# A change to a kernel

A Trainium2 kernel in raw Bass. Each change is traced through the code before it is run; then its result is given, and at the end why.

## The inputs

From the reference program:

~~~python
kernel_name = 'mk_gnn_preln_d4_gnn_r32_33dd9b'
~~~

The reference program's inputs, by name, type and shape:

~~~text
x: float32 [3125, 64]
src: int32 [103125]
dst: int32 [103125]
edge_attr_16: float32 [103125, 16]
edge_attr_32: float32 [103125, 32]
L0_gnn_W_l: float32 [64, 64]
L0_gnn_b_l: float32 [64]
L0_gnn_W_r: float32 [64, 64]
L0_gnn_W_e: float32 [16, 64]
L0_gnn_b_e: float32 [64]
L1_gnn_W: float32 [64, 64]
L1_gnn_b: float32 [64]
L2_gnn_weights: float32 [3, 64, 64]
L3_gnn_W_f: float32 [160, 64]
L3_gnn_b_f: float32 [64]
L3_gnn_W_s: float32 [160, 64]
L3_gnn_b_s: float32 [64]
L3_gnn_gamma: float32 [64]
L3_gnn_beta: float32 [64]
~~~

## The kernel

This version passes the check below. Parts that the changes do not touch are left out, as marked.

~~~python
import concourse.bass as bass
from concourse import mybir
from concourse.bass import ds
from contextlib import ExitStack
N_NODES = 3125
FEAT = 64
N_EDGES = 103125
P = 128
TILES = -(-N_NODES // P)
NPAD = TILES * P
LAST = N_NODES - (TILES - 1) * P
CHUNKS = -(-N_EDGES // (8 * P)) * 8
PAIRS = CHUNKS // 2
PAIRS_PER_ROW = 4
PAIR_ROWS = PAIRS // PAIRS_PER_ROW
QUADS = CHUNKS // 4
EDGE_F = 32
EDGE_D = 16
LAYERS = 5
# ... lines 20 to 25 stand in the diff
    f32, bf16, i32, i16 = mybir.dt.float32, mybir.dt.bfloat16, mybir.dt.int32, mybir.dt.int16
    ALU, ACT, AX = mybir.AluOpType, mybir.ActivationFunctionType, mybir.AxisListType
    table_p = nc.dram_tensor("table_p", [NPAD, 2 * FEAT], f32, kind="Internal").ap()
    table_q = nc.dram_tensor("table_q", [NPAD, 2 * FEAT], f32, kind="Internal").ap()
    with ExitStack() as ctx:
        def sb(name, shape, dt):
            return ctx.enter_context(nc.sbuf_tensor(name, shape, dt))
        def sem(name):
            return ctx.enter_context(nc.semaphore(name))
        adj = sb("adj", [P, TILES * NPAD], bf16)
        arena = sb("arena", [P, ARENA], bf16)
        A3 = adj[:, :].rearrange("p (k d) -> p k d", k=TILES)
        def views(base, wanted, limit):
            found, at = {}, 0
            for name, words, dt in wanted:
                v = base[:, at:at + 2 * words]
                found[name] = v if dt == bf16 else v.bitcast(dt)
# ... lines 43 to 57 stand in the diff
        xs, hs, ts = (L[k].rearrange("p (t f) -> p t f", f=FEAT) for k in ("x", "h", "t"))
        y12 = L["y12"].rearrange("p (t f) -> p t f", f=2 * FEAT)
        y3 = L["y3"].rearrange("p (t f) -> p t f", f=66)
        t12 = L["t12"].rearrange("p (s n) -> p s n", s=2)
        t3 = L["t3"].rearrange("p (s n) -> p s n", s=2)
        SLOTS = 8
        M = views(adj, [("node_iota", NPAD // 2, i16), ("srcf", CHUNKS, f32), ("src_i", CHUNKS, i32),
                        ("dst_i", CHUNKS, i32), ("oh", SLOTS * NPAD // 2, bf16), ("e_t", 2 * 512, f32),
                        ("gp", 2 * 512, f32), ("gq", 2 * 512, f32), ("z", 2 * 512, f32),
                        ("en", 2 * 256, f32), ("ab", 2 * 256, f32), ("ln", 2 * 256, f32),
                        ("hm", 2 * 256, f32), ("m1", 256, bf16), ("m2", 256, bf16), ("m3", 256, bf16),
                        ("msg", TILES * FEAT, f32), ("pq", 2 * 256, f32), ("zeros", 256, bf16),
# ... lines 70 to 82 stand in the diff
        wlast = sb("wlast", [ECAT, FEAT], f32)
        wpq = sb("wpq", [FEAT, 4 * FEAT], f32)
        bpq = sb("bpq", [1, 4 * FEAT], f32)
# ... lines 86 to 114 stand in the diff
        s_cat = sem("s_cat"); s_catT = sem("s_catT"); s_catS = sem("s_catS"); s_catO = sem("s_catO")
        s_catU = sem("s_catU")
        s_pq = [sem(f"s_pq{b}") for b in range(2)]; s_io3 = sem("s_io3"); s_idx3 = sem("s_idx3"); s_in3 = sem("s_in3")
        s_et = [sem(f"s_et{b}") for b in range(2)]; s_g = [sem(f"s_g{b}") for b in range(2)]
        s_z = sem("s_z"); s_add1 = sem("s_add1"); s_add = sem("s_add"); s_en = sem("s_en"); s_ab = sem("s_ab")
        s_e2 = sem("s_e2"); s_ln = sem("s_ln"); s_one = sem("s_one"); s_rcp = sem("s_rcp"); s_mx = sem("s_mx")
        s_hm = sem("s_hm"); s_m1 = sem("s_m1"); s_r1 = sem("s_r1"); s_m2 = sem("s_m2"); s_m3 = sem("s_m3")
        s_oh3 = sem("s_oh3"); s_sc = sem("s_sc"); s_now = sem("s_now"); s_go = sem("s_go"); s_z3 = sem("s_z3");
# ... lines 123 to 132 stand in the diff
                                   skip_runtime_bounds_check_because="a tile's pairs end at its last pair")
            return ds(c, 1)
        n_weights = 0
        @block.sync
        def _(sp):
            nonlocal n_weights
            sp.dma_start(S["dst_i"], dst_cols).then_inc(s_in, 16)
# ... lines 140 to 151 stand in the diff
            for l, w in enumerate(w_list):
                moves += [(w12[0:64, l, 0:64], w), (w12[64:128, l, 0:64], w), (w3[0:64, l, 0:64], w)]
            moves += [(wroot[:, :], sage_wr), (wlast[0:16, :], sage_we), (wlast[16:17, :], sage_be),
                      (wlast[17:18, :], sage_bl)]
# ... lines 156 to 158 left out
                          (bpq[:, 128 + 64 * k:128 + 64 * (k + 1)], b_row),
                          (wedge[:, 64 * k:64 * (k + 1)], w[128:160, :])]
            for k, v in enumerate((gcn_b, gamma, beta)):
                moves.append((vecs[:, k, :], v.rearrange("o f -> (o f)").partition_broadcast(P)))
# ... lines 163 to 170 stand in the diff
                b = t % 2
                v = M["pq"][:, 256 * b:256 * (b + 1)]
                sp.dma_start(table_p[P * t:P * (t + 1), :], v[:, 0:128]).then_inc(s_pq[b], 16)
                sp.dma_start(table_q[P * t:P * (t + 1), :], v[:, 128:256]).then_inc(s_pq[b], 16)
            sp.dma_start(M["src_i"], src_cols).then_inc(s_in3, 16)
            sp.dma_start(M["dst_i"], dst_cols).then_inc(s_in3, 16)
            with sp.Fori(0, QUADS // 2) as i:
                for b in range(2):
                    sp.wait_ge(s_z, 2 * i + b + 1)
                    sp.dma_start(M["e_t"][0:EDGE_F, 512 * b:512 * (b + 1)],
                                 e32t[:, ds(i * 1024 + 512 * b, 512)]).then_inc(s_et[b], 16)
            sp.wait_ge(s_fin, 1)
            full = (TILES - 1) * P
            sp.dma_start(out[0:full, :].rearrange("(t p) f -> p t f", p=P), xs[:, 0:TILES - 1, :]).then_inc(s_out, 16)
            sp.dma_start(out[full:N_NODES, :], xs[0:LAST, TILES - 1, :]).then_inc(s_out, 16)
            sp.wait_ge(s_out, 32)
# ... lines 187 to 207 stand in the diff
            pool.wait_ge(s_idx3, 1)
            for b in range(2):
                pool.wait_ge(s_pq[b], 32 * ((TILES + 1 - b) // 2))
            with pool.Fori(0, QUADS // 2) as i:
                for b in range(2):
                    pool.wait_ge(s_add, 2 * i + b + 1)
                    now = M["now"][:, 8 * b:8 * b + 8]
                    g.tensor_copy(now[:, 0:4], M["src_i"][:, ds(i * 8 + 4 * b, 4)])
                    g.tensor_copy(now[:, 4:8], M["dst_i"][:, ds(i * 8 + 4 * b, 4)]).then_inc(s_now, 1)
                    pool.wait_ge(s_now, 2 * i + b + 1)
                    pool.sem_inc(s_go, 1)
                    for c in range(4):
                        o = 512 * b + 128 * c
                        g.indirect_dma_start(out=M["gp"][:, o:o + 128], out_offset=None, in_=table_p,
                                             in_offset=bass.IndirectOffsetOnAxis(ap=now[:, c:c + 1], axis=0)
                                             ).then_inc(s_g[b], 16)
                        g.indirect_dma_start(out=M["gq"][:, o:o + 128], out_offset=None, in_=table_q,
                                             in_offset=bass.IndirectOffsetOnAxis(ap=now[:, 4 + c:5 + c], axis=0)
                                             ).then_inc(s_g[b], 16)
        @block.vector
        def _(v):
            dve = nc.vector
            chain = [0]
            def link(ins):
                chain[0] += 1
                ins.then_inc(s_ch, 1)
                v.wait_ge(s_ch, chain[0])
            dve.memset(w12[:], 0.0)
            dve.memset(bpq[:], 0.0)
# ... lines 237 to 332 stand in the diff
            wide = [P, TILES, FEAT]
            def over(s):
                return s.unsqueeze(2).broadcast_to(wide)
            n_std = [0]
            def layernorm_relu():
                link(dve.tensor_reduce(stat[:, 0, :], xs, AX.X, ALU.add))
                link(dve.tensor_scalar(stat[:, 0, :], stat[:, 0, :], -1.0 / FEAT, None, ALU.mult))
                link(dve.tensor_tensor(hs, xs, over(stat[:, 0, :]), ALU.add))
                link(dve.tensor_tensor(ts, hs, hs, ALU.mult))
                link(dve.tensor_reduce(stat[:, 1, :], ts, AX.X, ALU.add))
                dve.tensor_scalar(stat[:, 1, :], stat[:, 1, :], 1.0 / FEAT, 1e-5, ALU.mult, ALU.add).then_inc(s_var, 1)
                n_std[0] += 1
                v.wait_ge(s_std, n_std[0])
                link(dve.reciprocal(stat[:, 2, :], stat[:, 2, :]))
                link(dve.tensor_tensor(hs, hs, over(stat[:, 2, :]), ALU.mult))
                link(dve.tensor_scalar(hs, hs, 0.0, None, ALU.max))
            def split_y(y, l):
                link(dve.tensor_copy(y12[:, :, 0:FEAT], y))
                link(dve.tensor_tensor(ts, y, y12[:, :, 0:FEAT], ALU.subtract))
                link(dve.tensor_copy(y12[:, :, FEAT:2 * FEAT], ts))
                dve.tensor_tensor(y3[:, :, 0:FEAT], ts, y12[:, :, FEAT:2 * FEAT], ALU.subtract).then_inc(s_y, 1)
            link(dve.memset(y3[:, :, FEAT:FEAT + 2], 1.0))
            ps3 = [bank(2), bank(3)]
            po = [bank(4), bank(5)]
            for l in range(LAYERS):
# ... lines 358 to 361 left out
                elif l == 1:
                    link(dve.tensor_tensor(ts, hs, over(scale[:, 1, :]), ALU.mult))
# ... lines 364 to 368 left out
                for g in range(GROUPS):
# ... lines 370 to 377 left out
                    tt = slice(4 * g, 4 * g + n)
# ... lines 379 to 383 left out
                    dve.tensor_tensor(ts[:, tt, :], o[:, 0:n, 0:FEAT], sc.unsqueeze(2).broadcast_to([P, n, FEAT]),
                                      ALU.mult).then_inc(s_used, 1)
                v.wait_ge(s_used, GROUPS * (l + 1) + 2)
                if l == 0:
                    v.wait_ge(s_e16, 16 * TILES)
                    dve.tensor_tensor(ecat[:, :, 0:EDGE_D], ecat[:, :, 0:EDGE_D],
                                      ecat[:, :, EDGE_D:EDGE_D + 1].broadcast_to([P, TILES, EDGE_D]),
                                      ALU.mult).then_inc(s_cat, 1)
                    d24 = adj[:, 0:(TILES - 1) * (NPAD + P)].rearrange("p (k d) -> p k d", k=TILES - 1)[:, :, 0:P]
                    link(dve.tensor_tensor(d24, d24, ident16[:, :].unsqueeze(1).broadcast_to([P, TILES - 1, P]), ALU.add))
                    dl = A3[:, TILES - 1, NPAD - P:NPAD]
                    link(dve.tensor_tensor(dl, dl, ident16[:, :], ALU.add))
                    link(dve.tensor_scalar(scale[:, 2, :], cnt[:, :], 1.0, None, ALU.add))
                    link(dve.reciprocal(scale[:, 2, :], scale[:, 2, :]))
                    dve.tensor_copy(stat[:, 1, :], scale[:, 2, :]).then_inc(s_var, 1)
# ... lines 399 to 402 left out
                    for g in range(GROUPS):
                        n = min(4, TILES - 4 * g)
                        v.wait_ge(s_catO, g + 1)
                        dve.tensor_tensor(xs[:, 4 * g:4 * g + n, :], xs[:, 4 * g:4 * g + n, :],
                                          bank(0, FEAT * n).rearrange("p (t f) -> p t f", f=FEAT),
                                          ALU.add).then_inc(s_catU, 1)
                    v.wait_ge(s_catU, GROUPS)
                elif l == 1:
                    link(dve.tensor_tensor(xs, xs, ts, ALU.add))
                    link(dve.tensor_tensor(xs, xs, vecs[:, 0:1, :].broadcast_to(wide), ALU.add))
                elif l == 4:
                    link(dve.tensor_tensor(xs, xs, ts, ALU.add))
            layernorm_relu()
            v.sem_inc(s_cat, 1)
            for t in range(TILES):
# ... lines 418 to 421 left out
                dve.tensor_copy(M["pq"][:, 256 * b:256 * (b + 1)], bank(b, 256)).then_inc(s_catU, 1)
            v.wait_ge(s_in3, 32)
            v.wait_ge(s_io3, 1)
            link(dve.tensor_copy(M["srcf"], M["src_i"]))
            link(dve.memset(M["zeros"], 0.0))
            link(dve.tensor_scalar(M["dst_i"], M["dst_i"], float(N_NODES - 1), None, ALU.min))
            dve.tensor_scalar(M["src_i"], M["src_i"], float(N_NODES - 1), None, ALU.min).then_inc(s_idx3, 1)
            v.sem_inc(s_add, 2)
            v.wait_ge(s_idx3, 1)
            with v.Fori(0, QUADS // 2) as i:
                for b in range(2):
                    q = i * 2 + b
                    def half(name, lo=0, n=256):
                        return M[name][:, n * b + lo:n * b + lo + n]
                    def one_hot(c):
                        slot = 4 * b + c
                        v.wait_ge(s_sc, i * 8 + (4 * b + c + 1))
                        dve.tensor_scalar(M["oh"][:, slot * NPAD:(slot + 1) * NPAD], M["node_iota"],
                                          M["srcf"][:, ds(i * 8 + 4 * b + c, 1)], None,
                                          ALU.is_equal).then_inc(s_oh3, 1)
# ... lines 442 to 444 left out
                    dve.tensor_tensor(zb, M["gp"][:, 512 * b:512 * (b + 1)], bank(4 + b), ALU.add).then_inc(s_add1, 1)
                    v.wait_ge(s_add1, q + 1)
                    dve.tensor_tensor(zb, zb, M["gq"][:, 512 * b:512 * (b + 1)], ALU.add).then_inc(s_add, 1)
# ... lines 448 to 452 left out
                    dve.tensor_scalar(en, en, 1.0, None, ALU.add).then_inc(s_one, 1)
                    v.wait_ge(s_ln, q + 1)
                    dve.scalar_tensor_tensor(ln, z3[:, :, FEAT:P], 0.0, ln, ALU.max, ALU.add).then_inc(s_mx, 1)
# ... lines 456 to 459 left out
                    dve.tensor_tensor(hm, en, ln, ALU.mult).then_inc(s_hm, 1)
# ... lines 461 to 464 left out
                    v.wait_ge(s_m1, q + 1)
                    dve.tensor_tensor(half("hm"), half("hm"), m1, ALU.subtract).then_inc(s_r1, 1)
                    one_hot(3)
# ... lines 468 to 474 stand in the diff
            link(dve.tensor_scalar(bn[:, 0, :], bank(6, FEAT), -1.0 / N_NODES, None, ALU.mult))
            link(dve.tensor_tensor(msg, msg, bn[:, 0:1, :].broadcast_to(wide), ALU.add))
            dve.tensor_tensor(ts, msg, msg, ALU.mult).then_inc(s_sq, 1)
            v.wait_ge(s_sqs, 1)
            dve.tensor_scalar(bn[:, 1, :], bank(7, FEAT), 1.0 / N_NODES, 1e-5, ALU.mult, ALU.add).then_inc(s_bnv, 1)
            v.wait_ge(s_bns, 1)
            link(dve.reciprocal(bn[:, 2, :], bn[:, 2, :]))
            link(dve.tensor_tensor(bn[:, 2, :], bn[:, 2, :], vecs[:, 1, :], ALU.mult))
            link(dve.tensor_tensor(msg, msg, bn[:, 2:3, :].broadcast_to(wide), ALU.mult))
            link(dve.tensor_tensor(msg, msg, vecs[:, 2:3, :].broadcast_to(wide), ALU.add))
            dve.tensor_tensor(xs, xs, msg, ALU.add).then_inc(s_fin, 1)
        @block.scalar
# ... lines 487 to 498 stand in the diff
                act.wait_ge(s_var, n_var[0])
                a.activation(stat[:, 2, :], stat[:, 1, :], ACT.Sqrt).then_inc(s_std, 1)
            def cat_group(at, with_last):
# ... lines 502 to 504 left out
                if with_last:
                    a.copy(t3[0:ECAT, b, 0:P * n], bank(7)[0:ECAT, 0:P * n])
                a.copy(t12[0:FEAT, b, 0:P * n], bank(6)[0:FEAT, 0:P * n]).then_inc(s_catS, 1)
            for l in range(LAYERS):
                if l < 3:
                    root()
                for g in range(GROUPS):
# ... lines 512 to 516 left out
                    a.copy(t12[:, b, 0:P * n], bank(b, P * n)).then_inc(s_t12, 1)
# ... lines 518 to 525 left out
            with act.Fori(0, QUADS // 2) as i:
                for b in range(2):
# ... lines 528 to 540 left out
                    a.copy(M["m1"][:, 256 * b:256 * (b + 1)], M["hm"][:, 256 * b:256 * (b + 1)]).then_inc(s_m1, 1)
                    act.wait_ge(s_r1, q + 1)
                    a.copy(M["m2"][:, 256 * b:256 * (b + 1)], M["hm"][:, 256 * b:256 * (b + 1)]).then_inc(s_m2, 1)
            act.wait_ge(s_bnv, 1)
            a.activation(bn[:, 2, :], bn[:, 1, :], ACT.Sqrt).then_inc(s_bns, 1)
        @block.tensor
        def _(pe):
# ... lines 548 to 586 stand in the diff
                if G >= 2:
                    pe.wait_ge(s_t12, G - 1)
                    pe.wait_ge(s_t3, G - 1)
                for k in range(TILES):
                    mm(bank(b, n), y12[:, k, :], A3[:, k, 512 * g:512 * g + n], start=(k == 0), stop=(k == TILES - 1))
                for k in range(TILES):
                    last = mm(bank(2 + b)[0:65, 0:n], y3[:, k, 0:65], A3[:, k, 512 * g:512 * g + n],
                              start=(k == 0), stop=(k == TILES - 1))
                last.then_inc(s_agg, 1)
            def project(l, g):
# ... lines 597 to 601 left out
                for i in range(min(4, TILES - 4 * g)):
                    o = ps[:, 512 * (4 + b) + P * i:512 * (4 + b) + P * i + 65]
                    mm(o, t12[:, b, P * i:P * (i + 1)], w12[:, l, :], start=True, stop=False)
                    last = mm(o, t3[0:65, b, P * i:P * (i + 1)], w3[:, l, :], start=False, stop=True)
                last.then_inc(s_proj, 1)
            def cat_group(at, with_last):
                g = at % GROUPS
                n = min(4, TILES - 4 * g)
                for i in range(n):
                    last = nc.tensor.transpose(bank(6)[0:FEAT, P * i:P * (i + 1)], hs[:, 4 * g + i, :], ident[:, :])
                    if with_last:
                        last = nc.tensor.transpose(bank(7)[0:ECAT, P * i:P * (i + 1)], ecat[:, 4 * g + i, :], ident[:, :])
                last.then_inc(s_catT, 1)
                pe.wait_ge(s_catS, at + 1)
            pe.wait_ge(s_w, 16 * n_weights)
            pe.sem_inc(s_used, 2)
            for l in range(LAYERS):
# ... lines 619 to 626 left out
                if l == 0:
                    pe.wait_ge(s_cat, 1)
                    for g in range(GROUPS):
# ... lines 630 to 633 left out
                        for i in range(n):
                            o = bank(0)[:, FEAT * i:FEAT * (i + 1)]
                            mm(o, t12[0:FEAT, b, P * i:P * (i + 1)], wroot[:, :], start=True, stop=False)
                            last = mm(o, t3[0:ECAT, b, P * i:P * (i + 1)], wlast[:, :], start=False, stop=True)
                        last.then_inc(s_catO, 1)
            pe.wait_ge(s_cat, 2)
            for g in range(GROUPS):
                b, n = g % 2, min(4, TILES - 4 * g)
                cat_group(GROUPS + g, False)
                for i in range(n):
# ... lines 644 to 646 left out
                    o = bank(t % 2, 4 * FEAT)
                    mm(o, t12[0:FEAT, b, P * i:P * (i + 1)], wpq[:, :], start=True, stop=False)
                    mm(o, ones[0:1, :], bpq[:, :], start=False, stop=True).then_inc(s_catO, 1)
# ... lines 650 to 653 left out
            pe.sem_inc(s_z, 2)
            pe.sem_inc(s_sc, SLOTS)
            def attributes(q, b, trips):
                pe.wait_ge(s_et[b], trips * 16 + 16)
                pe.wait_ge(s_add, q + 1)
                for c in range(4):
                    last = mm(ps[:, 512 * (4 + b) + P * c:512 * (4 + b) + P * (c + 1)],
                              M["e_t"][0:EDGE_F, 512 * b + P * c:512 * b + P * (c + 1)], wedge[:, :],
                              start=True, stop=True)
                last.then_inc(s_z, 1)
            def scatter(q, b):
                pe.wait_ge(s_m3, q + 1)
                for c in range(4):
                    pe.wait_ge(s_oh3, q * 4 + (c + 1))
                    row0 = (4 * b + c) * NPAD
                    for k in range(TILES):
                        for part in ("m1", "m2", "m3"):
                            last = mm(ps[:, FEAT * k:FEAT * (k + 1)], M["oh"][:, row0 + P * k:row0 + P * (k + 1)],
                                      M[part][:, 256 * b + FEAT * c:256 * b + FEAT * (c + 1)], start=False, stop=False)
                    last.then_inc(s_sc, 1)
# ... lines 674 to 682 left out
            for k in range(4):
                last = mm(ps[:, 512 * k:512 * k + 1], M["zeros"][:, 0:P], M["zeros"][:, 0:1], start=False, stop=True)
            last.then_inc(s_tile, 1)
            msg = M["msg"].rearrange("p (t f) -> p t f", f=FEAT)
            pe.wait_ge(s_msg, 1)
            for t in range(TILES):
                last = mm(bank(6, FEAT), ones[:, :], msg[:, t, :], start=(t == 0), stop=(t == TILES - 1))
            last.then_inc(s_sum, 1)
            pe.wait_ge(s_sq, 1)
            for t in range(TILES):
                rows = P if t < TILES - 1 else LAST
                last = mm(bank(7, FEAT), ones[0:rows, :], ts[0:rows, t, :], start=(t == 0), stop=(t == TILES - 1))
            last.then_inc(s_sqs, 1)
def kernel(x, src, dst, edge_attr_16, edge_attr_32, L0_gnn_W_l, L0_gnn_b_l, L0_gnn_W_r, L0_gnn_W_e, L0_gnn_b_e,
# ... lines 697 to 707 left out
    dst_rows = padded(dst, CHUNKS * P, PAD).reshape(CHUNKS, P)
    row = lambda a: np.asarray(a).reshape(1, FEAT)
# ... lines 710 to 728 left out
~~~

## The check

Each version is built for the chip and then run in the instruction-level simulator with its race detector on. The run must end, and the outputs must be finite and agree with the reference within bounds. A version can fail by a data race, a semaphore race, a deadlock, NaN or inf, wrong values, a read of memory that it has not written, or a refusal by the build. The simulator fills memory that was never written with NaN and refuses most reads of bytes that still belong to an earlier tile.

## Change 1, to the kernel above

~~~diff
--- before.py
+++ after.py
@@ -20,6 +20,9 @@
 GROUPS = -(-TILES // 4)
 ECAT = EDGE_D + 2
 PAD = 4095
+WIN = 32
+WINDOWS = NPAD // WIN
+MOV = TILES * WIN
 ARENA = 18600
 def gnn_program(nc, x, src_cols, dst_cols, dst_rows, e16, e32t, sage_wl, sage_bl, sage_wr, sage_we,
                 sage_be, gcn_w, gcn_b, mean_wt, wf, bf_, ws, bs_, gamma, beta, out):
@@ -43,15 +46,22 @@
                 at += 2 * words
             assert at <= limit, at
             return found
-        B = views(arena, [("node_iota", NPAD // 2, i16), ("srcf", CHUNKS, f32), ("dstf", CHUNKS, f32),
-                          ("oh_src", NPAD, bf16), ("oh_dst", P, bf16), ("later", CHUNKS, f32),
-                          ("flag_ids", CHUNKS * 3 // 2, bf16), ("zeros", 256, bf16)], ARENA)
-        oh_src = B["oh_src"].rearrange("p (s n) -> p s n", s=2)
-        oh_dst = B["oh_dst"].rearrange("p (s n) -> p s n", s=2)
-        flag_ids = B["flag_ids"].rearrange("p (c k) -> p c k", k=3)
-        S = views(adj, [("src_i", CHUNKS, i32), ("dst_i", CHUNKS, i32), ("drow", 2 * 512, i32),
-                        ("ids_i", CHUNKS * 3, i32), ("ids", CHUNKS * 3 // 2, bf16), ("junk", P, bf16),
-                        ("pair_dst", PAIRS_PER_ROW * 256, i32)], TILES * NPAD)
+        B = views(arena, [("iota", MOV // 2, i16), ("key_lo", CHUNKS, f32), ("key_mv", CHUNKS, f32),
+                          ("oh_lo", P, bf16), ("oh_mv", MOV, bf16), ("tmp_i", P, i32), ("bounds", 8, f32),
+                          ("row", 5 * WINDOWS, f32), ("wgrid", 3 * WINDOWS, f32)], ARENA)
+        tmp_i, bounds = B["tmp_i"], B["bounds"]
+        row = B["row"][0:1, :].rearrange("p (k w) -> p k w", k=5)
+        wgrid = B["wgrid"].rearrange("p (k w) -> p k w", k=3)
+        oh_lo = B["oh_lo"].rearrange("p (s n) -> p s n", s=2)
+        oh_mv = B["oh_mv"].rearrange("p (s n) -> p s n", s=2)
+        S = views(adj, [("src_i", CHUNKS, i32), ("dst_i", CHUNKS, i32), ("ka", CHUNKS, i32), ("kb", CHUNKS, i32),
+                        ("pair_dst", PAIRS_PER_ROW * 256, i32), ("dlo", CHUNKS, f32), ("dhi", CHUNKS, i32),
+                        ("oh_dhi", CHUNKS * TILES // 2, bf16), ("oh_dlo", 8 * P // 2, bf16),
+                        ("seen", PAIRS * TILES // 2, bf16), ("seen_at", PAIRS * TILES, f32),
+                        ("rows", TILES * 256, i32), ("pair_no", PAIRS, i32), ("edge_no", 256, i32),
+                        ("node_no", TILES, i32), ("tile_no", TILES, i32), ("win_i", 3 * WINDOWS, i32),
+                        ("hit", PAIRS_PER_ROW * 2 * WINDOWS, f32)], TILES * NPAD)
+        hit = S["hit"].rearrange("p (q a w) -> p q a w", q=PAIRS_PER_ROW, a=2)
         L = views(arena, [("x", TILES * FEAT, f32), ("h", TILES * FEAT, f32), ("t", TILES * FEAT, f32),
                           ("y12", TILES * FEAT, bf16), ("y3", TILES * 33, bf16),
                           ("t12", 1024, f32), ("t3", 1024, f32)], ARENA)
@@ -70,13 +80,14 @@
                         ("now", 16, i32)], TILES * NPAD)
         ident = sb("ident", [P, P], f32)
         ident16 = sb("ident16", [P, P], bf16)
-        after = sb("after", [P, P], f32)
+        zeros = sb("zeros", [P, P], bf16)
         ones = sb("ones", [P, P], f32)
-        last_id = sb("last_id", [P, TILES], f32)
+        last_pair = sb("last_pair", [P, TILES], f32)
         cnt = sb("cnt", [P, TILES], f32)
         scale = sb("scale", [P, 3, TILES], f32)
         stat = sb("stat", [P, 3, TILES], f32)
         gat_i = sb("gat_i", [P, TILES], i32)
+        gat_e = sb("gat_e", [P, TILES], i32)
         w12 = sb("w12", [P, LAYERS, 65], f32)
         w3 = sb("w3", [65, LAYERS, 65], f32)
         wroot = sb("wroot", [FEAT, FEAT], f32)
@@ -86,29 +97,23 @@
         ecat = sb("ecat", [P, TILES, ECAT], f32)
         wedge = sb("wedge", [EDGE_F, 2 * FEAT], f32)
         vecs = sb("vecs", [P, 3, FEAT], f32)
-        bounds = sb("bounds", [P, 2 * PAIRS_PER_ROW], f32)
-        tgrid = sb("tgrid", [P, 2, TILES], f32)
         pnum = sb("pnum", [P, 2, PAIRS_PER_ROW], f32)
-        hit = sb("hit", [P, PAIRS_PER_ROW, 2, TILES], f32)
-        ext = sb("ext", [2 * TILES, 1], f32)
-        row = sb("row", [1, 5, TILES], f32)
-        trip = sb("trip", [1, 3, TILES], i32)
-        tmp_i = sb("tmp_i", [P, P], i32)
+        ext = sb("ext", [WINDOWS, 2], f32)
+        trip = sb("trip", [1, 3, WINDOWS], i32)
+        pnum_i = sb("pnum_i", [P, 8], i32)
         bn = sb("bn", [P, 3, FEAT], f32)
-        eps = sb("eps", [P, 1], f32)
         ps = ctx.enter_context(nc.psum_tensor("ps", [P, 8 * 512], f32))
         def bank(b, n=512):
             return ps[:, 512 * b:512 * b + n]
-        adj_acc = ps[:, 0:NPAD]
-        last_acc = ps[:, 7 * 512:7 * 512 + 1]
-        s_const = sem("s_const"); s_const_v = sem("s_const_v"); s_w = sem("s_w"); s_in = sem("s_in")
+        adj_acc = [ps[:, 0:MOV], ps[:, 1024:1024 + MOV]]
+        s_const = sem("s_const"); s_w = sem("s_w"); s_in = sem("s_in")
         s_wz = sem("s_wz")
         s_ch = sem("s_ch")
-        s_drow = [sem(f"s_drow{b}") for b in range(2)]; s_drow_free = sem("s_drow_free")
         s_pair = sem("s_pair"); s_hit = sem("s_hit"); s_hitT = sem("s_hitT"); s_ext = sem("s_ext")
         s_extT = sem("s_extT"); s_trip = sem("s_trip"); s_ready = sem("s_ready")
-        s_oh = sem("s_oh"); s_chunk = sem("s_chunk"); s_tile = sem("s_tile"); s_merge = sem("s_merge"); s_lastz = sem("s_lastz")
-        s_adj_v = sem("s_adj_v"); s_adj_a = sem("s_adj_a")
+        s_oh = sem("s_oh"); s_chunk = sem("s_chunk"); s_tile = sem("s_tile");
+        s_adj = sem("s_adj"); s_win = sem("s_win"); s_lp = sem("s_lp"); s_rows = sem("s_rows")
+        s_seen_c = sem("s_seen_c"); s_seen_o = sem("s_seen_o"); s_seen_a = sem("s_seen_a")
         s_x = sem("s_x"); s_gat = sem("s_gat"); s_e16 = sem("s_e16")
         s_var = sem("s_var"); s_std = sem("s_std"); s_y = sem("s_y"); s_agg = sem("s_agg")
         s_t12 = sem("s_t12"); s_t3 = sem("s_t3"); s_proj = sem("s_proj"); s_used = sem("s_used")
@@ -123,10 +128,10 @@
         s_msg = sem("s_msg"); s_sum = sem("s_sum"); s_sq = sem("s_sq"); s_sqs = sem("s_sqs")
         s_bnv = sem("s_bnv"); s_bns = sem("s_bns"); s_fin = sem("s_fin"); s_out = sem("s_out")
         block = ctx.enter_context(nc.Block())
-        def tile_trip(eng, t):
-            first = eng.value_load(trip[0:1, 0, ds(t, 1)], min_val=0, max_val=PAIRS - 1)
-            count = eng.value_load(trip[0:1, 1, ds(t, 1)], min_val=1, max_val=PAIRS)
-            before = eng.value_load(trip[0:1, 2, ds(t, 1)], min_val=0, max_val=PAIRS * TILES)
+        def window_trip(eng, t):
+            first = eng.value_load(trip[0:1, 0, ds(t, 1)], min_val=0, max_val=PAIRS - 2)
+            count = eng.value_load(trip[0:1, 1, ds(t, 1)], min_val=2, max_val=PAIRS)
+            before = eng.value_load(trip[0:1, 2, ds(t, 1)], min_val=0, max_val=PAIRS * WINDOWS)
             return first, count, before
         def chunk_of(first, j, a):
             c = nc.s_assert_within((first + j) * 2 + a, 0, CHUNKS - 1,
@@ -140,12 +145,6 @@
             sp.dma_start(S["src_i"], src_cols).then_inc(s_in, 16)
             sp.dma_start(S["pair_dst"][0:PAIR_ROWS, :],
                          dst_rows.rearrange("(r q) e -> r (q e)", r=PAIR_ROWS)).then_inc(s_pair, 16)
-            dflat = dst_rows.rearrange("c e -> (c e)")
-            with sp.Fori(0, QUADS // 2) as i:
-                for b in range(2):
-                    sp.wait_ge(s_drow_free, 2 * i + b + 1)
-                    sp.dma_start(S["drow"][:, 512 * b:512 * (b + 1)],
-                                 dflat[ds(i * 1024 + 512 * b, 512)].partition_broadcast(P)).then_inc(s_drow[b], 16)
             sp.wait_ge(s_wz, 1)
             w_list = [sage_wl, gcn_w] + [mean_wt[64 * l:64 * (l + 1), :] for l in range(3)]
             moves = []
@@ -163,8 +162,7 @@
             for to, of in moves:
                 sp.dma_start(to, of).then_inc(s_w, 16)
             n_weights = len(moves)
-            sp.wait_ge(s_adj_v, TILES + 1)
-            sp.wait_ge(s_adj_a, TILES + 1)
+            sp.wait_ge(s_adj, WINDOWS + 2)
             sp.dma_start(xs, x.rearrange("(t p) f -> p t f", p=P)).then_inc(s_x, 16)
             for t in range(TILES):
                 sp.wait_ge(s_catU, GROUPS + t + 1)
@@ -187,21 +185,27 @@
         @block.gpsimd
         def _(pool):
             g = nc.gpsimd
-            g.iota(B["node_iota"], pattern=[[1, NPAD]], base=0, channel_multiplier=0)
-            idv = S["ids_i"].rearrange("p (c k) -> p c k", k=3)
-            g.iota(idv[:, :, 0], pattern=[[512, QUADS], [0, 4]], base=0, channel_multiplier=0)
-            g.iota(idv[:, :, 1], pattern=[[0, QUADS], [128, 4]], base=0, channel_multiplier=0)
-            g.iota(idv[:, :, 2], pattern=[[0, CHUNKS]], base=1, channel_multiplier=1)
-            g.iota(tmp_i[:], pattern=[[1, P]], base=0, channel_multiplier=-1).then_inc(s_const, 1)
-            pool.wait_ge(s_const_v, 1)
-            g.iota(tmp_i[:, 0:25], pattern=[[P, TILES]], base=0, channel_multiplier=0)
-            g.iota(tmp_i[:, 25:50], pattern=[[P, TILES]], base=P, channel_multiplier=0)
-            g.iota(tmp_i[:, 50:54], pattern=[[1, 4]], base=1, channel_multiplier=4)
-            g.iota(tmp_i[:, 54:58], pattern=[[-1, 4]], base=PAIRS, channel_multiplier=-4).then_inc(s_const, 1)
+            g.iota(tmp_i[:], pattern=[[1, P]], base=0, channel_multiplier=-1)
+            g.iota(B["iota"], pattern=[[1, MOV]], base=0, channel_multiplier=0)
+            g.iota(S["win_i"][:, 0:WINDOWS], pattern=[[WIN, WINDOWS]], base=0, channel_multiplier=0)
+            g.iota(S["win_i"][:, WINDOWS:2 * WINDOWS], pattern=[[WIN, WINDOWS]], base=WIN, channel_multiplier=0)
+            g.iota(S["win_i"][:, 2 * WINDOWS:3 * WINDOWS], pattern=[[P, WINDOWS]], base=0, channel_multiplier=0)
+            g.iota(pnum_i[:, 0:4], pattern=[[1, 4]], base=1, channel_multiplier=4)
+            g.iota(pnum_i[:, 4:8], pattern=[[-1, 4]], base=PAIRS, channel_multiplier=-4)
+            g.iota(S["tile_no"], pattern=[[1, TILES]], base=0, channel_multiplier=0)
+            g.iota(S["node_no"], pattern=[[P, TILES]], base=0, channel_multiplier=1)
+            g.iota(S["edge_no"], pattern=[[1, 256]], base=1, channel_multiplier=0)
+            g.iota(S["pair_no"], pattern=[[1, PAIRS]], base=1, channel_multiplier=0).then_inc(s_const, 1)
+            pool.wait_ge(s_lp, 1)
+            pair_rows = dst_rows.rearrange("(r a) e -> r (a e)", a=2)
+            for t in range(TILES):
+                g.indirect_dma_start(out=S["rows"][:, 256 * t:256 * (t + 1)], out_offset=None, in_=pair_rows,
+                                     in_offset=bass.IndirectOffsetOnAxis(ap=gat_i[:, t:t + 1], axis=0)
+                                     ).then_inc(s_rows, 16)
             pool.wait_ge(s_gat, 1)
             for t in range(TILES):
                 g.indirect_dma_start(out=ecat[:, t, 0:EDGE_D], out_offset=None, in_=e16,
-                                     in_offset=bass.IndirectOffsetOnAxis(ap=gat_i[:, t:t + 1], axis=0)
+                                     in_offset=bass.IndirectOffsetOnAxis(ap=gat_e[:, t:t + 1], axis=0)
                                      ).then_inc(s_e16, 16)
             pool.wait_ge(s_used, LAYERS * GROUPS + 2)
             g.iota(M["node_iota"], pattern=[[1, NPAD]], base=0, channel_multiplier=0).then_inc(s_io3, 1)
@@ -237,96 +241,102 @@
             link(dve.memset(w3[:], 0.0))
             dve.memset(w3[64:65, :, 64:65], 1.0).then_inc(s_wz, 1)
             dve.memset(ones[:], 1.0)
-            dve.memset(eps[:], 1e-5)
-            dve.memset(last_id[:], 0.0)
-            dve.memset(B["zeros"], 0.0)
+            dve.memset(zeros[:], 0.0)
             v.wait_ge(s_const, 1)
             dve.tensor_scalar(ident[:], tmp_i[:], 0.0, None, ALU.is_equal)
             dve.tensor_scalar(ident16[:], tmp_i[:], 0.0, None, ALU.is_equal)
-            dve.tensor_copy(S["ids"], S["ids_i"])
-            dve.tensor_scalar(after[:], tmp_i[:], 0.0, None, ALU.is_gt).then_inc(s_const_v, 1)
+            dve.tensor_copy(wgrid[:, :, :], S["win_i"].rearrange("p (a w) -> p a w", a=3))
+            link(dve.tensor_copy(pnum[:, :, :], pnum_i[:, :].rearrange("p (a t) -> p a t", a=2)))
+            v.wait_ge(s_pair, 16)
+            r = slice(0, PAIR_ROWS)
+            pd = S["pair_dst"][r, :].rearrange("p (q e) -> p q e", q=PAIRS_PER_ROW)
+            dve.tensor_reduce(bounds[r, 0:4], pd, AX.X, ALU.min)
+            link(dve.tensor_reduce(bounds[r, 4:8], pd, AX.X, ALU.max))
+            for q in range(PAIRS_PER_ROW):
+                dve.tensor_scalar(hit[r, q, 0, :], wgrid[r, 0, :], bounds[r, 4 + q:5 + q], None, ALU.is_le).then_inc(s_ch, 1)
+            chain[0] += PAIRS_PER_ROW
+            v.wait_ge(s_ch, chain[0])
+            for q in range(PAIRS_PER_ROW):
+                dve.scalar_tensor_tensor(hit[r, q, 0, :], wgrid[r, 1, :], bounds[r, q:q + 1], hit[r, q, 0, :],
+                                         ALU.is_gt, ALU.mult).then_inc(s_ch, 1)
+            chain[0] += PAIRS_PER_ROW
+            v.wait_ge(s_ch, chain[0])
+            for q in range(PAIRS_PER_ROW):
+                dve.tensor_scalar(hit[r, q, 1, :], hit[r, q, 0, :], pnum[r, 0, q:q + 1], None, ALU.mult).then_inc(s_ch, 1)
+            chain[0] += PAIRS_PER_ROW
+            v.wait_ge(s_ch, chain[0])
+            for q in range(PAIRS_PER_ROW):
+                last = dve.tensor_scalar(hit[r, q, 0, :], hit[r, q, 0, :], pnum[r, 1, q:q + 1], None, ALU.mult)
+            last.then_inc(s_hit, 1)
             v.wait_ge(s_in, 32)
-            dve.tensor_copy(B["srcf"], S["src_i"])
-            link(dve.tensor_copy(B["dstf"], S["dst_i"]))
-            v.wait_ge(s_const, 2)
-            dve.tensor_copy(tgrid[:, :, :], tmp_i[:, 0:50].rearrange("p (a t) -> p a t", a=2))
-            dve.tensor_copy(pnum[:, :, :], tmp_i[:, 50:58].rearrange("p (a t) -> p a t", a=2))
-            v.wait_ge(s_pair, 16)
-            pd = S["pair_dst"][0:PAIR_ROWS, :].rearrange("p (q e) -> p q e", q=PAIRS_PER_ROW)
-            dve.tensor_reduce(bounds[0:PAIR_ROWS, 0:4], pd, AX.X, ALU.min)
-            link(dve.tensor_reduce(bounds[0:PAIR_ROWS, 4:8], pd, AX.X, ALU.max))
-            r = slice(0, PAIR_ROWS)
-            for q in range(PAIRS_PER_ROW):
-                link(dve.tensor_scalar(hit[r, q, 0, :], tgrid[r, 0, :], bounds[r, 4 + q:5 + q], None, ALU.is_le))
-                link(dve.scalar_tensor_tensor(hit[r, q, 0, :], tgrid[r, 1, :], bounds[r, q:q + 1], hit[r, q, 0, :],
-                                              ALU.is_gt, ALU.mult))
-                dve.tensor_scalar(hit[r, q, 1, :], hit[r, q, 0, :], pnum[r, 0, q:q + 1], None, ALU.mult).then_inc(s_ch, 1)
-                chain[0] += 1
-                v.wait_ge(s_ch, chain[0])
-                link(dve.tensor_scalar(hit[r, q, 0, :], hit[r, q, 0, :], pnum[r, 1, q:q + 1], None, ALU.mult))
-            dve.memset(row[:, 4, :], 0.0).then_inc(s_hit, 1)
+            src_i, dst_i, ka, kb = S["src_i"], S["dst_i"], S["ka"], S["kb"]
+            dve.tensor_scalar(ka, dst_i, 5, 7, ALU.logical_shift_right, ALU.logical_shift_left)
+            link(dve.tensor_scalar(kb, src_i, P - 1, None, ALU.bitwise_and))
+            link(dve.tensor_tensor(B["key_lo"], ka, kb, ALU.add))
+            dve.tensor_scalar(ka, src_i, 7, 5, ALU.logical_shift_right, ALU.logical_shift_left)
+            link(dve.tensor_scalar(kb, dst_i, WIN - 1, None, ALU.bitwise_and))
+            link(dve.tensor_tensor(B["key_mv"], ka, kb, ALU.add))
+            dve.tensor_scalar(S["dhi"], dst_i, 7, None, ALU.logical_shift_right)
+            link(dve.tensor_scalar(kb, dst_i, P - 1, None, ALU.bitwise_and))
+            link(dve.tensor_copy(S["dlo"], kb))
+            oh_dhi = S["oh_dhi"].rearrange("p (c t) -> p c t", t=TILES)
+            big = [P, CHUNKS, TILES]
+            link(dve.tensor_tensor(oh_dhi, S["tile_no"].unsqueeze(1).broadcast_to(big),
+                                   S["dhi"].unsqueeze(2).broadcast_to(big), ALU.is_equal))
             v.wait_ge(s_hitT, 1)
-            dve.tensor_reduce(ext[:, :], ps[0:2 * TILES, 0:PAIR_ROWS * 4], AX.X, ALU.max).then_inc(s_ext, 1)
+            dve.tensor_reduce(ext[:, 0:1], ps[0:WINDOWS, 0:PAIRS], AX.X, ALU.max)
+            dve.tensor_reduce(ext[:, 1:2], ps[0:WINDOWS, 512:512 + PAIRS], AX.X, ALU.max).then_inc(s_ext, 1)
             v.wait_ge(s_extT, 1)
-            er = ps[0:1, 512:512 + 2 * TILES]
-            link(dve.tensor_scalar(row[:, 0, :], er[:, 0:TILES], -1.0, float(PAIRS), ALU.mult, ALU.add))
-            link(dve.tensor_scalar(row[:, 0, :], row[:, 0, :], float(PAIRS - 1), None, ALU.min))
-            link(dve.tensor_tensor(row[:, 1, :], er[:, TILES:2 * TILES], row[:, 0, :], ALU.subtract))
-            link(dve.tensor_scalar(row[:, 1, :], row[:, 1, :], 1.0, None, ALU.max))
+            er = ps[0:1, 1024:1024 + 2 * WINDOWS]
+            link(dve.memset(row[:, 4, :], 0.0))
+            link(dve.tensor_scalar(row[:, 0, :], er[:, 0:WINDOWS], -1.0, float(PAIRS), ALU.mult, ALU.add))
+            link(dve.tensor_scalar(row[:, 0, :], row[:, 0, :], float(PAIRS - 2), None, ALU.min))
+            link(dve.tensor_tensor(row[:, 1, :], er[:, WINDOWS:2 * WINDOWS], row[:, 0, :], ALU.subtract))
+            link(dve.tensor_scalar(row[:, 1, :], row[:, 1, :], 2.0, None, ALU.max))
             link(dve.tensor_tensor_scan(row[:, 2, :], row[:, 1, :], row[:, 4, :], 0.0, ALU.add, ALU.add))
             link(dve.tensor_tensor(row[:, 3, :], row[:, 2, :], row[:, 1, :], ALU.subtract))
             dve.tensor_copy(trip[:, 0:2, :], row[:, 0:2, :])
             link(dve.tensor_copy(trip[:, 2, :], row[:, 3, :]))
-            v.sem_inc(s_drow_free, 2)
-            with v.Fori(0, QUADS // 2) as i:
-                for b in range(2):
-                    v.wait_ge(s_drow[b], i * 16 + 16)
-                    for c in range(4):
-                        col = ds(i * 8 + (4 * b + c), 1)
-                        ins = dve.scalar_tensor_tensor(
-                            S["junk"][:, 128 * (c % 2):128 * (c % 2) + 128],
-                            S["drow"][:, 512 * b + 128 * c:512 * b + 128 * c + 128], B["dstf"][:, col], after[:],
-                            ALU.is_equal, ALU.mult, accum_out=B["later"][:, col])
-                        ins.then_inc(s_merge, 1)
-                        v.wait_ge(s_merge, i * 8 + (4 * b + c + 1))
-                    v.sem_inc(s_drow_free, 1)
-            m0 = CHUNKS
-            link(dve.tensor_scalar(B["later"], B["later"], 0.0, None, ALU.is_equal))
-            link(dve.tensor_tensor(flag_ids, S["ids"].rearrange("p (c k) -> p c k", k=3),
-                                   B["later"].unsqueeze(2).broadcast_to([P, CHUNKS, 3]), ALU.mult))
-            dve.memset(last_acc, 0.0).then_inc(s_lastz, 1)
-            v.wait_ge(s_lastz, 1)
-            v.sem_inc(s_adj_v, 1)
+            v.sem_inc(s_seen_c, 8)
+            with v.Fori(0, PAIRS // 4) as i:
+                for c in range(8):
+                    v.wait_ge(s_seen_c, i * 8 + (c + 1))
+                    dve.tensor_scalar(S["oh_dlo"][:, P * c:P * (c + 1)], B["iota"][:, 0:P],
+                                      S["dlo"][:, ds(i * 8 + c, 1)], None, ALU.is_equal).then_inc(s_seen_o, 1)
+            v.wait_ge(s_seen_a, PAIRS // 2 + 2)
+            big = [P, PAIRS, TILES]
+            link(dve.scalar_tensor_tensor(
+                S["seen_at"].rearrange("p (r t) -> p r t", t=TILES), S["seen"].rearrange("p (r t) -> p r t", t=TILES),
+                0.0, S["pair_no"].unsqueeze(2).broadcast_to(big), ALU.is_gt, ALU.mult))
+            link(dve.tensor_reduce(last_pair[:], S["seen_at"].rearrange("p (r t) -> p t r", t=TILES), AX.X, ALU.max))
+            dve.tensor_scalar(gat_i[:], last_pair[:], -1.0, 0.0, ALU.add, ALU.max).then_inc(s_lp, 1)
+            v.wait_ge(s_rows, 16 * TILES)
+            rows = S["rows"].rearrange("p (t e) -> p t e", t=TILES)
+            big = [P, TILES, 256]
+            link(dve.tensor_tensor(rows, rows, S["node_no"].unsqueeze(2).broadcast_to(big), ALU.is_equal))
+            link(dve.tensor_tensor(rows, rows, S["edge_no"].unsqueeze(1).broadcast_to(big), ALU.mult))
+            link(dve.tensor_reduce(stat[:, 0, :], rows, AX.X, ALU.max))
+            link(dve.tensor_scalar(stat[:, 1, :], last_pair[:], 256.0, -257.0, ALU.mult, ALU.add))
+            link(dve.tensor_tensor(stat[:, 1, :], stat[:, 1, :], stat[:, 0, :], ALU.add))
+            link(dve.tensor_scalar(stat[:, 1, :], stat[:, 1, :], 0.0, None, ALU.max))
+            dve.tensor_copy(gat_e[:], stat[:, 1, :]).then_inc(s_gat, 1)
+            v.wait_ge(s_gat, 1)
             v.sem_inc(s_ready, 1)
-            def merge(t, wait_for):
-                v.wait_ge(s_merge, wait_for)
-                dve.tensor_tensor(last_id[:, ds(t, 1)], last_id[:, ds(t, 1)], last_acc,
-                                  ALU.max).then_inc(s_merge, 1)
-            with v.Fori(0, TILES) as t:
-                first, count, before = tile_trip(v, t)
+            def window_chunks(w, first, before, j):
+                for a in range(2):
+                    v.wait_ge(s_chunk, (before + j) * 2 + (a + 1))
+                    col = chunk_of(first, j, a)
+                    dve.tensor_scalar(oh_lo[:, a, :], B["iota"][:, 0:P], wgrid[:, 2, ds(w, 1)], B["key_lo"][:, col],
+                                      ALU.add, ALU.is_equal)
+                    dve.tensor_scalar(oh_mv[:, a, :], B["iota"], B["key_mv"][:, col], None,
+                                      ALU.is_equal).then_inc(s_oh, 1)
+            with v.Fori(0, WINDOWS) as w:
+                first, count, before = window_trip(v, w)
                 with v.Fori(0, count) as j:
-                    for a in range(2):
-                        v.wait_ge(s_chunk, (before + j) * 2 + (a + 1))
-                        merge(t, (before + j) * 2 + t * 2 + (m0 + a))
-                        col = chunk_of(first, j, a)
-                        dve.tensor_scalar(oh_src[:, a, :], B["node_iota"], B["srcf"][:, col], None, ALU.is_equal)
-                        dve.tensor_scalar(oh_dst[:, a, :], B["node_iota"][:, ds(t * P, P)], B["dstf"][:, col],
-                                          None, ALU.is_equal).then_inc(s_oh, 1)
-                for a in range(2):
-                    v.wait_ge(s_chunk, (before + count) * 2 + (a + 1))
-                    merge(t, (before + count) * 2 + t * 2 + (m0 + a))
-                v.wait_ge(s_merge, (before + count) * 2 + t * 2 + (m0 + 2))
-                dve.memset(last_acc, 0.0).then_inc(s_lastz, 1)
-                v.wait_ge(s_lastz, t + 2)
-                v.wait_ge(s_tile, t + 1)
-                dve.tensor_copy(A3[:, 16:TILES, ds(t * P, P)],
-                                ps[:, 2048:NPAD].rearrange("p (k d) -> p k d", d=P)).then_inc(s_adj_v, 1)
-            v.wait_ge(s_adj_v, TILES + 1)
-            v.wait_ge(s_adj_a, TILES + 1)
+                    window_chunks(w, first, before, j)
+            v.wait_ge(s_adj, WINDOWS + 2)
             v.wait_ge(s_w, 16 * n_weights)
-            link(dve.tensor_scalar(stat[:, 0, :], last_id[:], -1.0, 0.0, ALU.add, ALU.max))
-            dve.tensor_copy(gat_i[:], stat[:, 0, :]).then_inc(s_gat, 1)
-            link(dve.tensor_scalar(stat[:, 1, :], last_id[:], 0.0, None, ALU.is_gt))
+            link(dve.tensor_scalar(stat[:, 1, :], last_pair[:], 0.0, None, ALU.is_gt))
             dve.memset(ecat[:, :, EDGE_D + 1:ECAT], 1.0)
             link(dve.tensor_copy(ecat[:, :, EDGE_D], stat[:, 1, :]))
             v.wait_ge(s_x, 16)
@@ -468,7 +478,7 @@
                     v.wait_ge(s_m2, q + 1)
                     dve.tensor_tensor(m3, half("hm"), m2, ALU.subtract).then_inc(s_m3, 1)
             link(dve.tensor_tensor(xs, xs, hs, ALU.add))
-            v.wait_ge(s_tile, TILES + 1)
+            v.wait_ge(s_tile, 1)
             msg = M["msg"].rearrange("p (t f) -> p t f", f=FEAT)
             dve.tensor_copy(M["msg"], ps[:, 0:TILES * FEAT]).then_inc(s_msg, 1)
             v.wait_ge(s_sum, 1)
@@ -487,12 +497,19 @@
         def _(act):
             a = nc.scalar
             a.preload_act_table(ACT.Sqrt)
+            act.sem_inc(s_seen_a, 2)
+            with act.Fori(0, PAIRS // 4) as i:
+                for b in range(2):
+                    act.wait_ge(s_seen_c, i * 8 + (4 * b + 12))
+                    a.copy(S["seen"][:, ds(i * (4 * TILES) + 2 * TILES * b, 2 * TILES)],
+                           bank(4 + b, 2 * TILES)).then_inc(s_seen_a, 1)
             act.wait_ge(s_ready, 1)
-            act.sem_inc(s_adj_a, 1)
-            with act.Fori(0, TILES) as t:
-                act.wait_ge(s_tile, t + 1)
-                a.copy(A3[:, 0:16, ds(t * P, P)],
-                       ps[:, 0:2048].rearrange("p (k d) -> p k d", d=P)).then_inc(s_adj_a, 1)
+            act.sem_inc(s_adj, 2)
+            with act.Fori(0, WINDOWS // 2) as i:
+                for b in range(2):
+                    act.wait_ge(s_win, i * 2 + (b + 1))
+                    a.copy(A3[:, :, ds(i * (2 * WIN) + WIN * b, WIN)],
+                           adj_acc[b].rearrange("p (k d) -> p k d", d=WIN)).then_inc(s_adj, 1)
             n_var = [0]
             def root():
                 n_var[0] += 1
@@ -548,39 +565,45 @@
             mm = nc.tensor.matmul
             pe.wait_ge(s_hit, 1)
             r = slice(0, PAIR_ROWS)
-            for q in range(PAIRS_PER_ROW):
-                last = mm(ps[0:2 * TILES, q * PAIR_ROWS:(q + 1) * PAIR_ROWS],
-                          hit[r, q, :, :].rearrange("p a t -> p (a t)"), ident[r, 0:PAIR_ROWS], start=True, stop=True)
+            for a in range(2):
+                for q in range(PAIRS_PER_ROW):
+                    last = mm(ps[0:WINDOWS, 512 * a + q * PAIR_ROWS:512 * a + (q + 1) * PAIR_ROWS],
+                              hit[r, q, a, :], ident[r, 0:PAIR_ROWS], start=True, stop=True)
             last.then_inc(s_hitT, 1)
             pe.wait_ge(s_ext, 1)
-            mm(ps[0:1, 512:512 + 2 * TILES], ext[:, :], ident[0:2 * TILES, 0:2 * TILES], start=True,
-               stop=True).then_inc(s_extT, 1)
+            for a in range(2):
+                last = mm(ps[0:1, 1024 + WINDOWS * a:1024 + WINDOWS * (a + 1)], ext[:, a:a + 1],
+                          ident[0:WINDOWS, 0:WINDOWS], start=True, stop=True)
+            last.then_inc(s_extT, 1)
+            oh_dhi = S["oh_dhi"].rearrange("p (c t) -> p c t", t=TILES)
+            with pe.Fori(0, PAIRS // 4) as i:
+                for b in range(2):
+                    pe.wait_ge(s_seen_a, i * 2 + (b + 1))
+                    for c in range(4 * b, 4 * b + 4):
+                        pe.wait_ge(s_seen_o, i * 8 + (c + 1))
+                        o = bank(4 + b)[:, TILES * (c % 4 // 2):TILES * (c % 4 // 2 + 1)]
+                        mm(o, S["oh_dlo"][:, P * c:P * (c + 1)], oh_dhi[:, ds(i * 8 + c, 1), :],
+                           start=(c % 2 == 0), stop=(c % 2 == 1)).then_inc(s_seen_c, 1)
             pe.wait_ge(s_ready, 1)
-            pe.wait_ge(s_const_v, 1)
             pe.sem_inc(s_chunk, 2)
-            zl = B["zeros"][:, 0:P]
-            zr = B["zeros"][:, 0:512]
-            with pe.Fori(0, TILES) as t:
-                first, count, before = tile_trip(pe, t)
-                pe.wait_ge(s_adj_a, t + 1)
-                pe.wait_ge(s_adj_v, t + 1)
-                for k in range(7):
-                    n = min(512, NPAD - 512 * k)
-                    mm(bank(k, n), zl, zr[:, 0:n], start=True, stop=False)
-                with pe.Fori(0, count) as j:
-                    for a in range(2):
-                        pe.wait_ge(s_oh, (before + j) * 2 + (a + 1))
-                        for k in range(TILES):
-                            mm(adj_acc[:, P * k:P * (k + 1)], oh_src[:, a, P * k:P * (k + 1)], oh_dst[:, a, :],
-                               start=False, stop=False)
-                        pe.wait_ge(s_merge, (before + j) * 2 + t * 2 + (CHUNKS + a + 2))
-                        for k in range(3):
-                            last = mm(last_acc, oh_dst[:, a, :],
-                                      flag_ids[:, chunk_of(first, j, a), k], start=(k == 0), stop=(k == 2))
-                        last.then_inc(s_chunk, 1)
-                for k in range(7):
-                    last = mm(ps[:, 512 * k:512 * k + 1], zl, zr[:, 0:1], start=False, stop=True)
-                last.then_inc(s_tile, 1)
+            def window_chunks(b, first, before, j, start):
+                for a in range(2):
+                    pe.wait_ge(s_oh, (before + j) * 2 + (a + 1))
+                    for lo, n in ((0, 512), (512, MOV - 512)):
+                        last = mm(adj_acc[b][:, lo:lo + n], oh_lo[:, a, :], oh_mv[:, a, lo:lo + n],
+                                  start=start and a == 0, stop=False)
+                    last.then_inc(s_chunk, 1)
+            with pe.Fori(0, WINDOWS // 2) as i:
+                for b in range(2):
+                    w = i * 2 + b
+                    first, count, before = window_trip(pe, w)
+                    pe.wait_ge(s_adj, w + 1)
+                    window_chunks(b, first, before, 0, True)
+                    with pe.Fori(1, count) as j:
+                        window_chunks(b, first, before, j, False)
+                    for lo in (0, 512):
+                        last = mm(adj_acc[b][:, lo:lo + 1], zeros[:, :], zeros[:, 0:1], start=False, stop=True)
+                    last.then_inc(s_win, 1)
             def aggregate(l, g):
                 b, n = g % 2, min(4, TILES - 4 * g) * P
                 G = GROUPS * l + g
~~~

### Trace

1. The hunks in order.
 - Constants: `WIN = 32`, `WINDOWS = 100`, `MOV = 800`. Derived: TILES 25, NPAD 3200, CHUNKS 808, PAIRS 404, PAIR_ROWS 101.
 - Views: a new `B` in `arena` and a new `S` in `adj`.
 - Allocations: `zeros`, `last_pair`, `gat_e`, `pnum_i`, `ext` [100,2] and `trip` [1,3,100] added or resized; `after`, `last_id`, `tgrid`, `eps` dropped. `adj_acc` becomes two halves, banks 0-1 and 2-3.
 - Semaphores: `s_adj`, `s_win`, `s_lp`, `s_rows`, `s_seen_c/o/a` added; `s_const_v`, `s_drow`, `s_merge`, `s_lastz`, `s_adj_v/a` removed.
 - `window_trip` replaces `tile_trip`; the SP broadcast loop is gone; the x load waits on `s_adj`.
 - Pool: new iotas, plus 25 gathers into `rows`.
 - Vector: keys, window bounds, seen loop, last edge, window one-hots.
 - The final `s_tile` wait becomes 1. Scalar: seen copies and window copies. Tensor: hit, ext, seen and window matmuls.

2. Space. `B` in words: 400+808+808+128+800+128+8+500+300 = 3880, so 7760 of 18600. `S` is tight: 4·808+1024+808+808+10100+512+5050+10100+6400+404+256+25+25+300+800 = 39844 words, so 79688 of 80000. The assert holds. `adj` and `arena` take 160000+37200 bytes. The small tensors total about 12.8 KB, giving about 210.0 KB against about 212.8 KB usable (about 208 KiB, 224 less 16 KiB, in the Trainium skill's SBUF page). The small tensors shrink on balance, so it fits.

3. Iotas. Only the last one carries `.then_inc(s_const, 1)`. Each Q7 core serves its own partitions in order and completion needs all eight cores, so that count covers the earlier iotas. Every consumer sits after `v.wait_ge(s_const, 1)`; the gathers need other semaphores.

4. Hit grid. Are the batched increments sound? Each batch of four adds four to `s_ch`, then `v.wait_ge(s_ch, chain[0])` follows. `hit[...,1,:]` is finished before `hit[...,0,:]` is overwritten. The last write raises `s_hit`, and Vector is strict FIFO. Unit a=0 holds PAIRS−index, a=1 holds index+1.
 Tensor writes `ps[0:100, 512a+101q : +101]`, 404 columns in one bank; each `start` clears bits, not data. `ext` reduces 0:404 and 512:916, all written. The second product lands at 1024:1224, bank 2, matching `er`.

5. Trip table. An empty window gives first = min(404,402) = 402 and count = max(0−402,2) = 2. A window whose only pair is 403 gives 402 and 404−402 = 2. First 10 with last 10 gives count 2, reading pairs 10 and 11; pair 11 matches nothing in that window. The sum first+count never exceeds 404, and `pe.Fori(1, count)` always has a trip. `row[:, 4, :]` is zeroed with a link before the scan, so it is defined.

6. Keys. key_lo = (dst>>5)·128 + (src&127); key_mv = (src>>7)·32 + (dst&31). `oh_lo` is one where iota+128w equals key_lo, so dst is in window w. The product is [src&127, (src>>7)·32 + dst&31], copied to `A3[:, k, 32w+d]`, the layout `aggregate` reads. Does padding leak? A dst of 4095 gives window 127, beyond 99. All values stay under 16384, exact in fp32. The shifts and masks keep int32 in and out, where the skill's raw-bit mode is exact. `ka` and `kb` are rewritten only after the linked add that read them.

7. Seen loop. Vector seeds `s_seen_c` with 8, Scalar seeds `s_seen_a` with 2.
 - Trip 0: Vector waits 1..8, open at once. Tensor waits `s_seen_a` 1, then `s_seen_o` 1..4, then `s_seen_a` 2, then `s_seen_o` 5..8. Scalar waits 12 and 16, that is 8 plus 4 or 8 matmuls.
 - Trip 50: Vector slot 3 waits 404 = 8+396, chunk 395, the slot's former user. Tensor b=1 waits `s_seen_a` 102 = 2+100, so trip 49's bank 5 copy is done.
 - Trip 100: Scalar's last wait is 816 = 8+808. Vector then waits 204 = 2+202.
 Could Scalar's 12 be met without the matmuls? The seed gives only 8; the rest comes from Tensor, which itself needs Vector's later one-hots. No.

8. Seen values. In bank 4+b, chunks c, c+1 share 25 columns, opened on even c and stopped on odd. The third chunk's `start` clears the bits of a finished group only. Each pair adds at most 256, exact in bf16. The copy at `i*100+50*b` lands pairs 4i+2b and +1 at r·25. The moving operand `oh_dhi[:, ds(i*8+c,1), :]` has a unit middle dimension against a two-dimensional output: 25 free elements on both sides, partitions from dim 0, so the hardware rule is met; the builder's shape test is not printed.

9. Last edge. `last_pair` is pair+1 or 0. `gat_i` is clamped and written before `s_lp`. Pool gathers `pair_rows` rows 0..403 of 256 words; 25 gathers give 400, equal to `v.wait_ge(s_rows, 16 * TILES)`, the total of all issued, so no partial count can pass. Position is 1..256, and 256·last_pair−257+position = 256·(last_pair−1)+position−1, the edge number. A node without edges clamps to 0 and is masked by `ecat[:, :, EDGE_D]`. `ecat` columns 0:16 are gathered earlier than before; Vector writes only 16 and 17 meanwhile, and `s_e16` still guards the use.

10. Does anything still read `S` when Scalar overwrites `adj`? `s_ready` follows `s_gat`, which follows linked reads of `rows`, `seen`, `edge_no` and `node_no`. The SP loads, PE's `hit` and `oh_dhi` reads, and the gathers finish before that. The window loop reads only `B`, `trip` and `zeros`.

11. Window loop. Chunk m waits `s_chunk` ≥ m+1 with 2 seeded: m=0 and 1 open, m=2 needs chunk 0's matmuls, the last user of slot 0. Tensor waits `s_oh` m+1; the count rides on `oh_mv`, after `oh_lo` in the FIFO. Window 0 and 1 see `s_adj` = 2. Window 2 waits 3, the copy of window 0 from banks 0-1. Scalar waits `s_win` 1..100. The end value is 102 = `WINDOWS + 2`.
 Both outputs, 512 and 288 columns, stay inside one bank. `start` fires once per bank per window, at j=0, a=0. Scalar reads banks 0-1 while Tensor writes 2-3. Bank 2 was read as `er` before `s_ready`, so no collision there.

12. Reuse of `arena`. The x load waits 102, which implies all copies, hence all matmuls, hence all one-hot writes and key reads. That closes the overlap with `L`.

13. Removed names. The printed remainder uses none of the dropped semaphores or tensors; `eps` has no printed reader, since the 1e-5 is added on Vector. Left-out lines could name one, which is not assumed. `s_tile` is now raised once, by the closing matmul, and waited for at 1.

14. Weighing. No fault was found. The riskiest new access is Scalar's write into `A3` over the staging views in `adj`; it is closed by `v.wait_ge(s_gat, 1)` before `v.sem_inc(s_ready, 1)`. What remains open is the builder's view of the unit dimension in step 8 and the unseen lines. The forecast is a pass.

Verdict before the run: it passes the check (chance of passing: 83 in 100).

### Result

The version passed the check.

## Why change 1 passed

A near version deadlocked:

~~~text
DeadlockException: Deadlock detected!
simulate(): machine quiescent with 51 timeline(s) still parked — deadlock:
  core 0 I-1358: parked on SemWait { wait: SyncWait { sync_type: semaphore, id: 114, ant_name: Some("s_tile"), wait_mode: sem_ge_imm, wait_value: Some(26), wait_reg: None }, receive_overhead_ns: 7 }
  core 0 I-1642: parked on SemWait { wait: SyncWait { sync_type: semaphore, id: 171, ant_name: Some("s_bnv"), wait_mode: sem_ge_imm, wait_value: Some(1), wait_reg: None }, receive_overhead_ns: 8 }
[cut]
~~~

From that version to this one:

~~~diff
--- before.py
+++ after.py
@@ -479,5 +479,5 @@
                     dve.tensor_tensor(m3, half("hm"), m2, ALU.subtract).then_inc(s_m3, 1)
             link(dve.tensor_tensor(xs, xs, hs, ALU.add))
-            v.wait_ge(s_tile, TILES + 1)
+            v.wait_ge(s_tile, 1)
             msg = M["msg"].rearrange("p (t f) -> p t f", f=FEAT)
             dve.tensor_copy(M["msg"], ps[:, 0:TILES * FEAT]).then_inc(s_msg, 1)
~~~

`s_tile` is the place that could most easily have broken. In the kernel before the change Tensor raised it once per destination tile, 25 times, and once more after the final scatter. Vector's last wait, `v.wait_ge(s_tile, TILES + 1)`, asked for all 26.

The change moves the per-window signal to `s_win`, so `last.then_inc(s_tile, 1)` survives only after the closing matmuls on `M["zeros"]`. The total is now 1, and `v.wait_ge(s_tile, 1)` asks for exactly that.

The near version kept the old wait. Its message shows I-1358 parked on `s_tile` at `wait_value: Some(26)`, which 25 removed raises can no longer supply. I-1642, parked on `s_bnv` at 1, follows: Vector raises `s_bnv` only after that wait. The two versions differ in this line alone. The rule comes from the code and the message: a wait may not ask for more than the remaining increments supply.

The new loops balance too. `s_adj` is seeded with 2 and gains 100, and both end waits ask for `WINDOWS + 2` = 102. The views in `adj` are free before Scalar writes `A3`, because `v.sem_inc(s_ready, 1)` follows `v.wait_ge(s_gat, 1)`.

On a chip. No chip run of this version is shown, and a pass in the simulator leaves that open.

The trace in hindsight. The forecast was right. Step 13 decided it: `s_tile` "is now raised once, by the closing matmul, and waited for at 1". Steps 7 and 11 close the new loops, step 10 the reuse of `adj` and step 12 that of `arena`.



Step 8 left open whether the builder accepts the unit middle dimension of `oh_dhi[:, ds(i*8+c,1), :]`; the pass settles that for the build. Step 13 left open whether an omitted line names a dropped tensor or semaphore; the pass settles that as well. Step 14 named the write into `A3` as the riskiest access, while the near version's run points at the `s_tile` count.

To carry over. When a loop that raised a semaphore is replaced, recount every remaining increment of that semaphore and compare the total with each wait that is left, including one far from the loop.
